# A change to a kernel

A Trainium2 kernel in Tile for eight cores. Each change is traced through the code before it is run; then its result is given, and at the end why.

## The inputs

From the reference program:

~~~python
kernel_name = 'mk_macaron_d1_jaxref_r4_bfeb35'
_drawn_inputs = setup_float32
def setup_float32(seed: int=0):
    np.random.seed(seed)
    _w = jnp.asarray
    def _L0_attn_setup():
        import jax, jax.numpy as jnp
        import numpy as np
        B, S, D = (4, 1024, 256)
        H = 16
        HD = D // H
        def feature_map(x):
            return jnp.exp(-jnp.square(x) * 0.5)
        key = jax.random.key(0)
        ks = jax.random.split(key, 9)
        s = 1.0 / np.sqrt(D)
        return {'x': jax.random.normal(ks[0], (B, S, D), dtype=jnp.float32), 'Wq': jax.random.normal(ks[1], (D, D), dtype=jnp.float32) * s, 'bq': jax.random.normal(ks[2], (D,), dtype=jnp.float32) * s, 'Wk': jax.random.normal(ks[3], (D, D), dtype=jnp.float32) * s, 'bk': jax.random.normal(ks[4], (D,), dtype=jnp.float32) * s, 'Wv': jax.random.normal(ks[5], (D, D), dtype=jnp.float32) * s, 'bv': jax.random.normal(ks[6], (D,), dtype=jnp.float32) * s, 'Wo': jax.random.normal(ks[7], (D, D), dtype=jnp.float32) * s, 'bo': jax.random.normal(ks[8], (D,), dtype=jnp.float32) * s}
    _L0_attn_in = _L0_attn_setup()
    def _L0_ffn_setup():
        import jax, jax.numpy as jnp
        import numpy as np
        CAPACITY_FACTOR = 1.25
        key = jax.random.key(0)
        k1, k2, k3, k4 = jax.random.split(key, 4)
        B, T, D, F, E = (4, 1024, 256, 1024, 8)
        s = 0.02
        return {'x': jax.random.normal(k1, (B, T, D), dtype=jnp.float32), 'wg': jax.random.normal(k2, (D, E), dtype=jnp.float32) * s, 'W1': jax.random.normal(k3, (E, D, F), dtype=jnp.float32) * s, 'b1': jnp.zeros((E, F), dtype=jnp.float32), 'W2': jax.random.normal(k4, (E, F, D), dtype=jnp.float32) * s, 'b2': jnp.zeros((E, D), dtype=jnp.float32)}
    _L0_ffn_in = _L0_ffn_setup()
    _d = {'L0_attn_x': _L0_attn_in['x'], 'L0_attn_Wq': _L0_attn_in['Wq'], 'L0_attn_bq': _L0_attn_in['bq'], 'L0_attn_Wk': _L0_attn_in['Wk'], 'L0_attn_bk': _L0_attn_in['bk'], 'L0_attn_Wv': _L0_attn_in['Wv'], 'L0_attn_bv': _L0_attn_in['bv'], 'L0_attn_Wo': _L0_attn_in['Wo'], 'L0_attn_bo': _L0_attn_in['bo'], 'L0_ffn_wg': _L0_ffn_in['wg'], 'L0_ffn_W1': _L0_ffn_in['W1'], 'L0_ffn_b1': _L0_ffn_in['b1'], 'L0_ffn_W2': _L0_ffn_in['W2'], 'L0_ffn_b2': _L0_ffn_in['b2']}
    _x0 = _d['L0_attn_x']
    _d['L0_attn_x'] = jax.random.normal(jax.random.fold_in(jax.random.key(0), 1), (8, 512, 256), dtype=_x0.dtype)
    del _x0
    return _d
def setup_float32(seed=0):
    import zlib
    import numpy as np
    out = dict(_drawn_inputs(seed))
    spreads = {'L0_ffn_b1': (0.0, 0.8), 'L0_ffn_b2': (0.0, 0.776)}
    factors = {'L0_attn_bq': 5.461,
     'L0_attn_bk': 5.699,
     'L0_attn_bo': 7.665,
     'L0_ffn_wg': 3.876,
     'L0_ffn_W1': 5.173,
     'L0_ffn_W2': 4.786}
    for name, (base, spread) in spreads.items():
        noise = np.random.default_rng([zlib.crc32(name.encode()), seed]).standard_normal(out[name].shape)
        drawn = base * np.exp(spread * noise) if base else spread * noise
        out[name] = jnp.asarray(drawn.astype(out[name].dtype))
    for name, factor in factors.items():
        out[name] = (out[name] * factor).astype(out[name].dtype)
    return out
def setup_inputs():
    return {k: jnp.asarray(v).astype(jnp.bfloat16) for k, v in setup_float32(0).items()}
~~~

## The kernel

This version passes the check below. Parts that the changes do not touch are left out, as marked.

~~~python
from concourse import bass, mybir
from concourse.replica_groups import get_dma_mask_from_physical, logical_to_physical_core_id
from concourse.libnrt import PhysicalAddress
F32 = mybir.dt.float32
BF = mybir.dt.bfloat16
FP = mybir.dt.float16
I32 = mybir.dt.int32
ACT = mybir.ActivationFunctionType
ALU = mybir.AluOpType
AX = mybir.AxisListType
ENG = mybir.EngineType
E, D, F, T, NT, CAP = 8, 256, 1024, 512, 4, 641
W = 512
NB = 3
WF = 160
WG = 256
ORDER = [1, 2, 3, 4, 5, 6, 7, 0]
GROUP = [list(range(8))]
def input_shard_spec():
    return {"L0_attn_x": (("core_a", "core_b", "hbm"), None, None)}
def kernel(tc, ins, outs):
    nc = tc.nc
    x = ins["L0_attn_x"]
    out = outs[0]
    PE, SC, V, G = nc.tensor, nc.scalar, nc.vector, nc.gpsimd
    with (
        tc.sbuf_pool(name="const", bufs=1) as cp,
        tc.sbuf_pool(name="wk", bufs=1) as wk,
        tc.sbuf_pool(name="hp", bufs=2) as hp,
        tc.manual_schedule(engines={ENG.PE, ENG.Activation, ENG.DVE, ENG.Pool}),
    ):
        psum = {}
        def open_psum(name):
            psum["cm"] = tc.psum_pool(name=name, bufs=1)
            psum["pool"] = psum["cm"].__enter__()
        def close_psum():
            psum["cm"].__exit__(None, None, None)
        def bank(shape, dt, name):
            return psum["pool"].tile(shape, dt, name=name, tag="b", bufs=8)
        def bank2(name, tag="b"):
            return psum["pool"].tile([128, W], F32, name=name, tag=tag, bufs=2)
        def bank_pair(name):
            return psum["pool"].tile([128, 2, W], F32, name=name, tag="p", bufs=2)
        def fbank(name):
            return bank([128, W], F32, name)
        open_psum("ps1")
        x_sb = wk.tile([128, NT, D], BF, name="x_sb", tag="x_sb")
        xin = x[0].rearrange("(t p) d -> p t d", p=128)
        nc.sync.dma_start(out=x_sb[:, 0:2, :], in_=xin[:, 0:2, :])
        SC.dma_start(out=x_sb[:, 2:4, :], in_=xin[:, 2:4, :])
        wg_sb = cp.tile([128, 2, E], BF, name="wg_sb")
        SC.dma_start(out=wg_sb[:], in_=ins["L0_ffn_wg"].rearrange("(p k) e -> p k e", k=2))
        rows = cp.tile([128, 128], BF, name="rows")
        V.memset(rows[64:128, :], 0.0)
        rows2 = cp.tile([8, D], BF, name="rows2")
        ones2 = cp.tile([128, D], FP, name="ones2")
        V.memset(ones2[:], 1.0)
        ones = ones2[:, 0:128]
        brow = cp.tile([128, 4, D], BF, name="brow")
        V.memset(brow[:].rearrange("p a b -> p (a b)").bitcast(F32), 0.0)
        w1_sb = [cp.tile([128, 2, F], BF, name=f"w1_{e}") for e in range(E)]
        w2_sb = [cp.tile([128, 8, D], BF, name=f"w2_{e}") for e in range(E)]
        wa = {n: cp.tile([128, 2, D], BF, name="wa_" + n) for n in "qkvo"}
        def load_w1(e):
            src = ins["L0_ffn_W1"][e].rearrange("(p k) f -> p k f", k=2)
            for k in range(2):
                nc.sync.dma_start(out=w1_sb[e][:, k, :], in_=src[:, k, :])
        def load_w2(e):
            src = ins["L0_ffn_W2"][e].rearrange("(f p) d -> p f d", p=128)
            for k in range(2):
                nc.sync.dma_start(out=w2_sb[e][:, 4 * k : 4 * k + 4, :], in_=src[:, 4 * k : 4 * k + 4, :])
        load_w1(ORDER[0])
        for j in range(E):
# ... lines 74 to 86 left out
        cm0 = cp.tile([128, D], BF, name="cm0")
        V.memset(cm0[:], -1.0 / D)
        eps = cp.tile([128, 1], F32, name="eps")
        V.memset(eps[:], 1e-5)
        idf = cp.tile([128, 128], FP, name="idf")
        G.affine_select(out=idf[:], in_=ones, pattern=[[-1, 128]], compare_op=ALU.is_equal,
                        fill=0.0, base=0, channel_multiplier=1)
        desc = cp.tile([128, 1, E], F32, name="desc")
        G.iota(desc[:, 0, :], pattern=[[-1, E]], base=E, channel_multiplier=0, allow_small_or_imprecise_dtypes=True)
        tri = cp.tile([128, 128], FP, name="tri")
        G.affine_select(out=tri[:], in_=ones, pattern=[[1, 128]], compare_op=ALU.is_gt,
                        fill=0.0, base=0, channel_multiplier=-1)
        base_f = cp.tile([128, 1, E], F32, name="base_f")
        G.iota(base_f[:, 0, :], pattern=[[W, E]], base=-2048 - W, channel_multiplier=0, allow_small_or_imprecise_dtypes=True)
        G.memset(base_f[:, 0, 0:1], (E - 1) * W - 2048.0)
        cmat = cp.tile([128, 2, D + 2], BF, name="cmat")
# ... lines 103 to 106 left out
        iota = cp.tile([128, E, W], FP, name="iota")
        G.iota(iota[:, :, 0:WF], pattern=[[W, E], [1, WF]], base=-2048, channel_multiplier=0,
               allow_small_or_imprecise_dtypes=True)
        tri8 = cp.tile([128, 8, 8], F32, name="tri8")
        G.affine_select(out=tri8[:], in_=ones2[:, 0:64].rearrange("p (a b) -> p a b", b=8),
                        pattern=[[1, 8], [-1, 8]], compare_op=ALU.is_gt, fill=0.0, base=0, channel_multiplier=0)
        ysta = wk.tile([128, E, 2, W], BF, name="ysta")
        G.memset(ysta[:].bitcast(F32), 0.0)
        idb = cp.tile([128, 128], BF, name="idb")
        V.tensor_copy(out=idb[:], in_=idf[:])
        yc = wk.tile([128, 2, 2 * W], BF, name="yc")
# ... lines 118 to 121 left out
        def bc(ap, shape):
            return ap.to_broadcast(shape)
        def rsqrt(dst, var, scale):
            SC.activation(out=dst, in_=var, func=ACT.Ln, bias=eps[:], scale=scale)
            SC.activation(out=dst, in_=dst, func=ACT.Exp, scale=-0.5)
        SH = [128, NT, E]
        def keep_warm(n, a):
            for i in range(n):
                PE.matmul(a, lhsT=idf[:], rhs=ones2[:], start=True, stop=True, skip_group_check=True)
        def route(lg, rstd, L):
            R = {}
            mx = wk.tile([128, NT, 1], F32, name=f"mx{L}")
            V.tensor_reduce(out=mx[:, :, 0], in_=lg, axis=AX.X, op=ALU.max)
            eq = wk.tile(SH, F32, name=f"eq{L}")
            V.tensor_tensor(out=eq[:], in0=lg, in1=bc(mx[:], SH), op=ALU.is_ge)
            V.tensor_tensor(out=eq[:], in0=eq[:], in1=bc(desc[:], SH), op=ALU.mult)
            m2 = wk.tile([128, NT, 1], F32, name=f"m2{L}")
            V.tensor_reduce(out=m2[:, :, 0], in_=eq[:], axis=AX.X, op=ALU.max)
            oh = wk.tile(SH, FP, name=f"oh{L}")
            V.tensor_tensor(out=oh[:], in0=bc(desc[:], SH), in1=bc(m2[:], SH), op=ALU.is_equal)
            step = wk.tile(SH, FP, name=f"step{L}")
# ... lines 143 to 150 left out
            if L == 2:
                upto = wk.tile(SH, FP, name="upto")
# ... lines 153 to 162 left out
            if L == 2:
                lc = wk.tile(SH, F32, name=f"lc{L}")
                V.tensor_tensor(out=lc[:], in0=lg, in1=bc(mx[:], SH), op=ALU.subtract)
                V.tensor_tensor(out=lc[:], in0=lc[:], in1=bc(rstd[:].unsqueeze(2), SH), op=ALU.mult)
                cnt = wk.tile([1, E], I32, name=f"cnt{L}")
                V.tensor_scalar(out=cnt[:], in0=pr[0:1, 0, :], scalar1=1.0, scalar2=None, op0=ALU.max)
                ohs = wk.tile(SH, F32, name=f"ohs{L}")
                V.tensor_tensor(out=ohs[:], in0=pr[:, 1 : 1 + NT, :], in1=oh[:], op=ALU.mult)
                xw = wk.tile([1, 1], I32, name=f"xw{L}")
                V.tensor_reduce(out=xw[:], in_=pr[0:1, 0, :], axis=AX.X, op=ALU.max)
                slot = wk.tile([128, NT], F32, name=f"slot{L}")
# ... lines 174 to 176 left out
            obase = wk.tile(SH, F32, name=f"obase{L}")
            V.tensor_tensor(out=obase[:], in0=oh[:], in1=bc(base_f[:], SH), op=ALU.mult)
            ob = wk.tile([128, NT], F32, name=f"ob{L}")
            V.tensor_reduce(out=ob[:], in_=obase[:], axis=AX.X, op=ALU.add)
            lc = wk.tile(SH, F32, name=f"lc{L}")
            V.tensor_tensor(out=lc[:], in0=lg, in1=bc(mx[:], SH), op=ALU.subtract)
            cnt = wk.tile([1, E], I32, name=f"cnt{L}")
            V.tensor_scalar(out=cnt[:], in0=pr[0:1, 0, :], scalar1=1.0, scalar2=None, op0=ALU.max)
            ohs = wk.tile(SH, F32, name=f"ohs{L}")
            V.tensor_tensor(out=ohs[:], in0=pr[:, 1 : 1 + NT, :], in1=oh[:], op=ALU.mult)
            xw = wk.tile([1, 1], I32, name=f"xw{L}")
            V.tensor_reduce(out=xw[:], in_=pr[0:1, 0, :], axis=AX.X, op=ALU.max)
            rk = wk.tile([128, NT], F32, name=f"rk{L}")
            V.tensor_reduce(out=rk[:], in_=ohs[:], axis=AX.X, op=ALU.add)
            slot = wk.tile([128, NT], F32, name=f"slot{L}")
            sti = wk.tile([1, E], I32, name=f"sti{L}")
            ts = wk.tile([128, 2, E], F32, name=f"ts{L}")
# ... lines 194 to 200 left out
        def starts2(R):
            ts = wk.tile([128, 2, E], F32, name="ts2")
            V.tensor_copy(out=ts[:, 0, :], in_=R["pr"][:, 0, :])
            V.tensor_copy(out=ts[:, 1, :], in_=R["pst"][:, 0, :])
            R["ts"] = ts
        def start_regs(R):
            ts = R["ts"]
            sti = wk.tile([1, 2, E], I32, name="sti2")
            V.tensor_copy(out=sti[:, 0, :], in_=ts[0:1, 1, :])
            V.tensor_scalar(out=sti[:, 1, :], in0=ts[0:1, 1, :], scalar1=ts[0:1, 0, E - 1 : E], scalar2=None, op0=ALU.add)
            R["sti"] = sti
        def load_counts(R, eng):
            _, vals = nc.values_load_multi_w_load_instructions(
                R["cnt"][:], engines=[eng], min_val=1, max_val=T,
                skip_runtime_bounds_check_because="a count of 512 one-hot rows, raised to at least 1")
            return vals
        def shapes(R, eng, nm, L):
            vals = load_counts(R, {"pe": ENG.PE, "act": ENG.Activation, "dve": ENG.DVE}[nm])
            for h in range(2):
                g = range(4 * h, 4 * h + 4)
                eng.move_shape([sreg[nm][i] for i in g], [[(1, vals[i])] for i in g])
                if nm == "pe" and L == 2:
                    eng.move_shape([sreg[nm][8 + i] for i in g], [[(0, vals[i])] for i in g])
                if nm == "act":
                    eng.move_shape([sreg[nm][8 + i] for i in g], [[(1, vals[i]), (W, NB)] for i in g])
                    if L == 2:
                        eng.move_shape([sreg[nm][16 + i] for i in g], [[(1, vals[i]), (W, 2)] for i in g])
        def softmax_terms(R, L):
            R["ex"] = wk.tile(SH, F32, name=f"ex{L}")
            SC.activation(out=R["ex"][:], in_=R["lc"][:], func=ACT.Exp)
            SC.preload_act_table(ACT.Gelu)
        def ptiles(L):
            return [(wk.tile([128, 5, W], BF, name=f"Pa{L}_{t}", tag=f"Pa{t}"),
                     wk.tile([128, 3, W], BF, name=f"Pb{L}_{t}", tag=f"Pb{t}")) for t in range(NT)]
        def pslice(P, t, es):
            return P[t][0][:, es, :] if es.stop <= 5 else P[t][1][:, es.start - 5 : es.stop - 5, :]
        def onehot(R, P, scale, es, ts=range(NT), eng=V):
            for t in ts:
                kw = dict(scalar2=scale[:, t : t + 1], op1=ALU.mult) if scale is not None else dict(scalar2=None)
                eng.tensor_scalar(out=pslice(P, t, es)[:, :, 0:WF], in0=iota[:, es, 0:WF],
                                scalar1=R["slot"][:, t : t + 1], op0=ALU.is_equal, **kw)
        def largest(R):
            _, (nmax,) = nc.values_load_multi_w_load_instructions(
                R["xw"][:], engines=[ENG.Pool], min_val=0, max_val=T,
                skip_runtime_bounds_check_because="the largest count of 512 one-hot rows")
            R["nmax"] = nmax
        def onehot_rest(R, P, scale):
            largest(R)
            nmax = R["nmax"]
            for lo, hi in ((WF, WG), (WG, W)):
                with tc.If(nmax > lo):
                    G.iota(iota[:, :, lo:hi], pattern=[[W, E], [1, hi - lo]], base=lo - 2048, channel_multiplier=0,
                           allow_small_or_imprecise_dtypes=True)
                    for t in range(NT):
                        kw = dict(scalar2=scale[:, t : t + 1], op1=ALU.mult) if scale is not None else dict(scalar2=None)
                        for es in (slice(0, 5), slice(5, 8)):
                            G.tensor_scalar(out=pslice(P, t, es)[:, :, lo:hi], in0=iota[:, es, lo:hi],
                                            scalar1=R["slot"][:, t : t + 1], op0=ALU.is_equal, **kw)
        def counts(R, L):
# ... lines 260 to 273 left out
            allc = wk.tile([128, 8, E], F32, name=f"allc{L}")
# ... lines 275 to 280 left out
        def capacity(R, L):
            mc = wk.tile([128, 8, E], F32, name=f"mc{L}")
            G.tensor_tensor(out=mc[:], in0=R["allc"][:], in1=bc(mask8[:], [128, 8, E]), op=ALU.mult)
            for n in (4, 2, 1):
                G.tensor_tensor(out=mc[:, 0:n, :], in0=mc[:, 0:n, :], in1=mc[:, n : 2 * n, :], op=ALU.add)
            if L == 2:
                G.tensor_tensor(out=mc[:, 0:1, :], in0=mc[:, 0:1, :], in1=R["ts"][:, 1:2, :], op=ALU.subtract)
            sc2 = wk.tile(SH, F32, name=f"sc2{L}")
            G.tensor_tensor(out=sc2[:], in0=R["oh"][:], in1=bc(mc[:, 0:1, :], SH), op=ALU.mult)
            for n in (4, 2, 1):
                G.tensor_tensor(out=sc2[:, :, 0:n], in0=sc2[:, :, 0:n], in1=sc2[:, :, n : 2 * n], op=ALU.add)
            gr = wk.tile([128, NT], F32, name=f"gr{L}")
            G.tensor_tensor(out=gr[:], in0=sc2[:, :, 0], in1=R["rk"][:], op=ALU.add)
            G.tensor_scalar(out=gr[:], in0=gr[:], scalar1=float(CAP), scalar2=0.5, op0=ALU.is_lt, op1=ALU.mult)
            cw = wk.tile([128, NT, 1], FP if L == 1 else F32, name=f"cw{L}")
            G.tensor_tensor(out=cw[:, :, 0], in0=R["sm"][:], in1=gr[:], op=ALU.mult)
            R["cw"] = cw
        def softmax_sum(R, L):
            comp = wk.tile([128, NT, 1], FP, name=f"comp{L}")
            if L == 2:
                cs = wk.tile([128, NT], F32, name="cs")
                V.tensor_scalar(out=cs[:], in0=R["slot"][:], scalar1=R["ts"][:, 0, E - 1 : E], scalar2=None, op0=ALU.add)
                wrap = wk.tile([128, NT], F32, name="wrap")
                V.tensor_scalar(out=wrap[:], in0=cs[:], scalar1=float(T), scalar2=-float(T), op0=ALU.is_ge, op1=ALU.mult)
                V.tensor_tensor(out=comp[:, :, 0], in0=cs[:], in1=wrap[:], op=ALU.add)
                R["comp"] = comp
                return
            sc1 = wk.tile(SH, F32, name=f"sc1{L}")
            V.tensor_tensor(out=sc1[:], in0=R["oh"][:], in1=bc(R["ts"][:, 1:2, :], SH), op=ALU.mult)
            cr = wk.tile([128, NT], F32, name=f"cr{L}")
            V.tensor_reduce(out=cr[:], in_=sc1[:], axis=AX.X, op=ALU.add)
            V.tensor_tensor(out=comp[:, :, 0], in0=cr[:], in1=R["rk"][:], op=ALU.add)
            R["comp"] = comp
            softmax_norm(R, L)
        def softmax_norm(R, L):
            sm = wk.tile([128, NT], F32, name=f"sm{L}")
            V.tensor_reduce(out=sm[:], in_=R["ex"][:], axis=AX.X, op=ALU.add)
            V.reciprocal(out=sm[:], in_=sm[:])
            R["sm"] = sm
        def row_of(col, name):
            pc = fbank("p" + name)[:] if name[-1] != "2" else bank2("p" + name)[:]
            for t in range(NT):
                PE.matmul(pc[:, t * 128 : (t + 1) * 128], lhsT=col[:, t, :].to_broadcast([128, 128]), rhs=idf[:],
                          start=True, stop=True, skip_group_check=True)
            r = wk.tile([128, T], FP, name=name, tag=name[:-1])
            SC.copy(out=r[:], in_=pc)
            return r
        def comp_rows(R, L):
            R["cb"] = row_of(R["comp"], f"compb{L}")
            R["PT"] = wk.tile([128, NT, T], FP, name="PT", tag="PT")
        def match(R, eng, cs):
            for c in cs:
                eng.tensor_scalar(out=R["PT"][:, c, :], in0=R["cb"][:], scalar1=pcol[:, c : c + 1], scalar2=None,
                                  op0=ALU.is_equal)
        def cw_rows(R, L):
            R["cwb"] = row_of(R["cw"], f"cwb{L}")
        def weigh(R, cs):
            for c in cs:
                V.tensor_tensor(out=R["PT"][:, c, :], in0=R["PT"][:, c, :], in1=R["cwb"][:], op=ALU.mult)
        def experts(R, P, scale, xl, L, hooks):
            spe, sdv = sreg["pe"], sreg["dve"]
            sac, sac4 = sreg["act"][0:8], sreg["act"][8:16]
            xg, h, psx, psy = {}, {}, {}, {}
            hook = lambda *key: hooks.get(key, lambda: None)()
            def gather_mm(j):
                e = ORDER[j]
                for k in range(2):
                    psx[e, k] = fbank(f"psx{L}_{e}_{k}")
                    for t in range(NT):
                        PE.matmul(psx[e, k][:].shape_from_register(spe[e]), lhsT=xl(t, k),
                                  rhs=pslice(P, t, slice(j, j + 1))[:, 0, :].shape_from_register(spe[e]), start=(t == 0), stop=(t == NT - 1))
            def gather_ev(j):
                e = ORDER[j]
                xg[e] = hp.tile([128, 2, W], BF, name=f"xg{L}_{e}", tag="xg", bufs=3)
                for k in range(2):
                    V.tensor_copy(out=xg[e][:, k, :].shape_from_register(sdv[e]),
                                  in_=psx[e, k][:].shape_from_register(sdv[e]))
            def up(j, pr_):
                e = ORDER[j]
                if e not in h:
                    h[e] = hp.tile([128, 8, W], BF, name=f"h{L}_{e}", tag="h")
                    h[e, 1] = hp.tile([128, NB, W], FP, name=f"hb{L}_{e}", tag="hb")
                for f in (2 * pr_, 2 * pr_ + 1):
                    ps = fbank(f"psh{L}_{e}_{f}")
                    for k in range(2):
                        PE.matmul(ps[:].shape_from_register(spe[e]), lhsT=w1_sb[e][:, k, f * 128 : (f + 1) * 128],
                                  rhs=xg[e][:, k, :].shape_from_register(spe[e]), start=(k == 0), stop=(k == 1))
                    if f < NB:
                        V.tensor_scalar(out=h[e, 1][:, f, :].shape_from_register(sdv[e]),
                                        in0=ps[:].shape_from_register(sdv[e]), scalar1=b1c(e, f), scalar2=None,
                                        op0=ALU.add)
                    else:
                        SC.activation(out=h[e][:, f, :].shape_from_register(sac[e]),
                                      in_=ps[:].shape_from_register(sac[e]), func=ACT.Gelu, bias=b1c(e, f))
            def up_last(j):
                e = ORDER[j]
                SC.activation(out=h[e][:, 0:NB, :].shape_from_register(sac4[e]),
                              in_=h[e, 1][:].shape_from_register(sac4[e]), func=ACT.Gelu)
            def down(j, f):
                e = ORDER[j]
                if f == FO[0]:
                    psy[e] = [fbank(f"psy{L}_{e}_{k}") for k in range(2)]
                for k in range(2):
                    PE.matmul(psy[e][k][:].shape_from_register(spe[e]), lhsT=w2_sb[e][:, f, k::2],
                              rhs=h[e][:, f, :].shape_from_register(spe[e]), start=(f == FO[0]), stop=(f == FO[-1]))
            def down_ev(j):
                e = ORDER[j]
                last = j == E - 1
                for k in range(2):
                    dst = yc[:, k, 0:W] if last else ysta[:, e, k, :]
                    if last and k == 1:
                        SC.activation(out=dst.shape_from_register(sac[e]), in_=psy[e][k][:].shape_from_register(sac[e]),
                                      func=ACT.Identity, bias=b2c(e, k))
                    else:
                        V.tensor_scalar(out=dst.shape_from_register(sdv[e]), in0=psy[e][k][:].shape_from_register(sdv[e]),
                                        scalar1=b2c(e, k), scalar2=None, op0=ALU.add)
                if not last:
                    G.tensor_copy(out=yc[:, :, bass.ds(R["start"][e], WF)], in_=ysta[:, e, :, 0:WF])
                if j == E - 2:
                    with tc.If(R["nmax"] > WF):
                        for u in ORDER[:-1]:
                            G.tensor_copy(out=yc[:, :, bass.ds(R["start"][u], W)], in_=ysta[:, u, :, :])
            FO = [3, 0, 1, 2, 4, 5, 6, 7]
            PO = [0, 2, 1, 3]
# ... lines 405 to 421 left out
            for e in range(E):
                if e + 1 < E:
                    for p in PO:
                        up(e + 1, p)
                    up_last(e + 1)
                if e + 2 == E:
                    SC.preload_act_table_set("natural_log_exp_and_others")
                if 1 < e < E - 1:
                    keep_warm(4, bank([128, D], F32, f"warme{e}")[:])
                for f in FO:
                    down(e, f)
                if e + 3 < E:
# ... lines 434 to 439 left out
        def experts2(R, xl, hooks):
            spe, sdv, sac = sreg["pe"], sreg["dve"], sreg["act"]
            h, psy, pair = {}, {}, {}
            hook = lambda *key: hooks.get(key, lambda: None)()
            P = [wk.tile([128, T], BF, name=f"P2_{t}", tag=f"Pa{t}") for t in range(NT)]
            xg = [wk.tile([128, 2, W], BF, name=f"xg2_{e}", tag=f"Pb{e}") if e < NT else
                  hp.tile([128, 2, W], BF, name=f"xg2_{e}", tag="xg", bufs=3) if e < E - 1 else
                  wk.tile([128, 2, W], BF, name=f"xg2_{e}", tag="x_sb") for e in range(E)]
            def up(e, f):
                if e not in h:
                    h[e] = hp.tile([128, 8, W], BF, name=f"h2_{e}", tag="h")
                    h[e, 1] = hp.tile([128, NB, W], FP, name=f"hb2_{e}", tag="hb")
                if f >= 4:
                    if f % 2 == 0:
                        pair[e] = bank_pair(f"psp2_{e}_{f}")
                    ps = pair[e][:, f % 2, :]
                    PE.matmul(ps.shape_from_register(spe[e]), lhsT=rows[:],
                              rhs=idb[:, 8 * e + f : 8 * e + f + 1].to_broadcast([128, W]).shape_from_register(spe[8 + e]),
                              start=True, stop=False)
                else:
                    ps = bank2(f"psh2_{e}_{f}")[:]
                for k in range(2):
                    PE.matmul(ps.shape_from_register(spe[e]), lhsT=w1_sb[e][:, k, f * 128 : (f + 1) * 128],
                              rhs=xg[e][:, k, :].shape_from_register(spe[e]), start=(k == 0 and f < 4), stop=(k == 1))
                if f >= 4:
                    if f % 2:
                        SC.activation(out=h[e][:, f - 1 : f + 1, :].shape_from_register(sac[16 + e]),
                                      in_=pair[e][:].shape_from_register(sac[16 + e]), func=ACT.Gelu)
                elif f < NB:
                    V.tensor_scalar(out=h[e, 1][:, f, :].shape_from_register(sdv[e]),
                                    in0=ps.shape_from_register(sdv[e]), scalar1=b1c(e, f), scalar2=None, op0=ALU.add)
                else:
                    SC.activation(out=h[e][:, f, :].shape_from_register(sac[e]),
                                  in_=ps.shape_from_register(sac[e]), func=ACT.Gelu, bias=b1c(e, f))
            def up_last(e):
                SC.activation(out=h[e][:, 0:NB, :].shape_from_register(sac[8 + e]),
                              in_=h[e, 1][:].shape_from_register(sac[8 + e]), func=ACT.Gelu)
            def down(e, f):
                if f == FO[0]:
                    psy[e] = [bank2(f"psy2_{e}_{k}", "y" if e < E - 1 else "b") for k in range(2)]
                for k in range(2):
                    PE.matmul(psy[e][k][:].shape_from_register(spe[e]), lhsT=w2_sb[e][:, f, k::2],
                              rhs=h[e][:, f, :].shape_from_register(spe[e]), start=(f == FO[0]), stop=(f == FO[-1]))
            def down_ev(e):
                last = e == E - 1
                for k in range(2):
                    dst = (yc[:, k, 0:W] if last else ysta[:, e, k, :])
                    if last and k == 1:
                        SC.activation(out=dst.shape_from_register(sac[e]), in_=psy[e][k][:].shape_from_register(sac[e]),
                                      func=ACT.Identity, bias=b2c(e, k))
                    else:
                        V.tensor_scalar(out=dst.shape_from_register(sdv[e]),
                                        in0=psy[e][k][:].shape_from_register(sdv[e]), scalar1=b2c(e, k),
                                        scalar2=None, op0=ALU.add)
                if e < E - 2:
                    G.tensor_copy(out=yc[:, :, bass.ds(R["out"][e], WF)], in_=ysta[:, e, :, 0:WF])
                elif e == E - 2:
                    for k in range(2):
                        V.tensor_copy(out=yc[:, k, bass.ds(R["vout"], WF)], in_=ysta[:, e, k, 0:WF])
                    with tc.If(R["vmax"] > WF):
                        V.tensor_copy(out=yc[:, :, bass.ds(R["vout"], W)], in_=ysta[:, e, :, :])
                if e == E - 3:
                    with tc.If(R["nmax"] > WF):
                        for u in range(E - 2):
                            G.tensor_copy(out=yc[:, :, bass.ds(R["out"][u], W)], in_=ysta[:, u, :, :])
            UO = [4, 5, 0, 1, 6, 7, 2, 3]
            FO = [4, 5, 6, 7, 3, 0, 1, 2]
            starts2(R)
            for t in range(NT):
                V.tensor_scalar(out=P[t][:], in0=iota[:, 4, :], scalar1=R["slot"][:, t : t + 1],
# ... lines 510 to 512 left out
            open_psum("ps2")
            psx = [bank2(f"psx{k}", "y") for k in range(2)]
            for t in range(NT):
                for k in range(2):
                    PE.matmul(psx[k][:], lhsT=xl(t, k), rhs=P[t][:], start=(t == 0), stop=(t == NT - 1))
            shapes(R, V, "dve", 2)
            V.tensor_tensor(out=mean2[:], in0=mean2[:], in1=x3c[:, :, D : D + 1], op=ALU.add)
            for t in range(NT):
                uncentre(t)
            V.tensor_copy(out=xg[0][:, 0, :].shape_from_register(sdv[0]), in_=psx[0][:].shape_from_register(sdv[0]))
            SC.activation(out=xg[0][:, 1, :].shape_from_register(sac[0]), in_=psx[1][:].shape_from_register(sac[0]),
                          func=ACT.Identity)
            V.tensor_copy(out=xgc[:, 0, 0:T], in_=psx[0][:])
            SC.copy(out=xgc[:, 1, 0:T], in_=psx[1][:])
            counts(R, 2)
            with tc.If(R["nmax"] > WF):
                for e in range(1, E):
                    G.tensor_copy(out=xg[e][:, :, WF:W], in_=xgc[:, :, bass.ds(R["start"][e] + WF, W - WF)])
            for e in range(1, E):
                G.tensor_copy(out=xg[e][:, :, 0:WF], in_=xgc[:, :, bass.ds(R["start"][e], WF)])
            for f in UO:
                up(0, f)
            up_last(0)
            hook("first")
            for e in range(E):
                ups = [lambda f=f: up(e + 1, f) for f in UO] if e + 1 < E else []
                downs = [lambda f=f: down(e, f) for f in FO]
                order = "uuuuu" + "du" * 3 + "ddddd" if e else "dddd" + "uuuu" + "ud" * 4
                for c in order:
                    if c == "d":
                        downs.pop(0)()
                    elif ups:
                        ups.pop(0)()
                    if len(ups) == 2 and c == "u":
                        hook(e)
                if e + 1 < E:
                    up_last(e + 1)
                if e > 2:
                    keep_warm(1 if e < E - 1 else 3, bank2(f"warme2{e}")[:, 0:D])
                down_ev(e)
        pidv = nc.partition_id([ENG.SP, ENG.Activation])
        xT = wk.tile([128, 2, T], BF, name="xT")
        pst = [bank([128, T], BF, f"pst{k}") for k in range(2)]
        for k in range(2):
            for t in range(NT):
                PE.transpose(out=pst[k][:, t * 128 : (t + 1) * 128], in_=x_sb[:, t, k::2], identity=idb[:])
        st1 = wk.tile([128, NT, 6], F32, name="st1")
        mv1 = wk.tile([128, NT, 2], F32, name="mv1")
        for t in range(2):
            V.bn_stats(out=st1[:, t, :], in_=x_sb[:, t, :])
        V.tensor_copy(out=xT[:, 0, :], in_=pst[0][:])
        SC.copy(out=xT[:, 1, :], in_=pst[1][:])
        psl = bank([128, 2 * NT, E], F32, "psl1")
        for k in range(2):
            PE.matmul(psl[:, NT, :], lhsT=ones, rhs=wg_sb[:, k, :], start=(k == 0), stop=(k == 1),
                      skip_group_check=True)
        for k2 in range(2):
            for k in range(2):
                PE.matmul(psl[:, NT + 1 + k2, :], lhsT=cmat[:, k, k2:D:2], rhs=wg_sb[:, k, :], start=(k == 0),
                          stop=(k == 1), skip_group_check=True)
        for t in range(NT):
            for k in range(2):
                PE.matmul(psl[:, t, :], lhsT=xT[:, k, t * 128 : (t + 1) * 128], rhs=wg_sb[:, k, :],
                          start=(k == 0), stop=(k == 1), skip_group_check=True)
        for t in range(2, NT):
            V.bn_stats(out=st1[:, t, :], in_=x_sb[:, t, :])
        for t in range(NT):
            V.bn_aggr(out=mv1[:, t, :], in_=st1[:, t, :])
        wgs = cp.tile([128, 1, E], F32, name="wgs")
        V.tensor_copy(out=wgs[:, 0, :], in_=psl[:, NT, :])
        lg1 = wk.tile(SH, F32, name="lg1")
        V.tensor_tensor(out=lg1[:], in0=bc(mv1[:, :, 0:1], SH), in1=bc(wgs[:], SH), op=ALU.mult)
        V.tensor_tensor(out=lg1[:], in0=psl[:, 0:NT, :], in1=lg1[:], op=ALU.subtract)
        wgc = cp.tile([128, 2, E], FP, name="wgc")
        rstd1 = wk.tile([128, NT], F32, name="rstd1")
        rsqrt(rstd1[:], mv1[:, :, 1], 1.0)
        nb1 = wk.tile([128, NT], F32, name="nb1")
        V.scalar_tensor_tensor(out=nb1[:], in0=mv1[:, :, 0], scalar=-1.0, in1=rstd1[:], op0=ALU.mult, op1=ALU.mult)
        xn1 = wk.tile([128, NT, D], FP, name="xn1", tag="xn")
# ... lines 592 to 599 left out
        cols = cp.tile([128, 80], F32, name="cols")
        def bias_cols():
            psb = bank([128, 80], BF, "psb")
            PE.transpose(out=psb[:, 0:64], in_=rows[0:64, :], identity=idb[0:64, 0:64])
            for k in range(2):
                PE.transpose(out=psb[:, 64 + 8 * k : 72 + 8 * k], in_=rows2[:, k::2], identity=idb[0:8, 0:8])
            V.tensor_copy(out=cols[:], in_=psb[:])
        b1c = lambda e, f: cols[:, 8 * e + f : 8 * e + f + 1]
        b2c = lambda e, k: cols[:, 64 + 8 * k + e : 65 + 8 * k + e]
        onehot_rest(R1, P1, None)
        mask8 = cp.tile([128, 8, 1], F32, name="mask8")
        G.tensor_copy(out=mask8[:], in_=tri8[:, bass.ds(pid, 1), :].rearrange("p a b -> p b a"))
        pcol = cp.tile([128, NT], F32, name="pcol")
# ... lines 613 to 616 left out
        xgc = wk.tile([128, 2, 2 * W], BF, name="xgc")
        G.memset(xgc[:].bitcast(F32), 0.0)
        bd1 = cp.tile([128, 8, 16], FP, name="bd1")
        bdo = cp.tile([128, 8, 16], FP, name="bdo")
        G.affine_select(out=bd1[:], in_=ones.rearrange("p (a b) -> p a b", b=16), pattern=[[-16, 8], [0, 16]],
                        compare_op=ALU.is_ge, fill=0.0, base=0, channel_multiplier=1)
        G.affine_select(out=bdo[:], in_=bd1[:], pattern=[[16, 8], [0, 16]],
                        compare_op=ALU.is_ge, fill=0.0, base=15, channel_multiplier=-1)
        HT = T // 2
# ... lines 626 to 628 left out
        def a_bias(i, js):
            for j in js:
                pq[i, j] = bank([128, 2, HT], F32, f"pqkv{j}{i}")
                for m in range(2):
                    PE.matmul(pq[i, j][:, m, :], lhsT=brow[:, j, m * 128 : (m + 1) * 128], rhs=ones2[:],
                              start=(m == 0), stop=False, skip_group_check=True)
        def residual1():
            for i in range(2):
                a = bank([128, 2, HT], F32, f"accc{i}")
                for k2 in range(2):
                    for k in range(2):
                        PE.matmul(a[:, k2, :], lhsT=cmat[:, k, k2:D:2], rhs=xT[:, k, hs[i]],
                                  start=(k == 0 and k2 == 0), stop=False, skip_group_check=True)
                accc.append(a)
# ... lines 643 to 650 left out
        ysc = wk.tile([128, NT, D + 2], BF, name="ysc", tag="ysc")
# ... lines 652 to 658 left out
        sq = [hp.tile([128, 2, HT], BF, name=f"sqx{i}", tag="sq") for i in range(2)]
        lnv = [hp.tile([128, HT], F32, name=f"lnv{i}", tag="lnv", bufs=1) for i in range(2)]
        rb = [hp.tile([128, 1, HT], FP, name=f"rb{i}", tag="rb") for i in range(2)]
        c2 = [hp.tile([128, 2, HT], BF, name=f"c2{i}", tag="sq2") for i in range(2)]
        xn2 = [hp.tile([128, 2, HT], FP, name=f"xn2{i}", tag="xn2") for i in range(2)]
        s4 = [hp.tile([128, 4, HT], FP, name=f"s4{i}", tag="s4") for i in range(2)]
        vb = [hp.tile([128, 2, HT], BF, name=f"vb{i}", tag="vb") for i in range(2)]
        eqk = {}
        qv = [hp.tile([128, 2, HT], BF, name=f"qv{i}", tag="qv") for i in range(2)]
        x3b = wk.tile([128, 2, T], BF, name="x3b")
        def a_accc(i, ks=(0, 1)):
            for k in ks:
                for c in range(NT):
                    PE.matmul(accc[i][:, k, :], lhsT=ysc[:, c, k:D:2], rhs=R1["PT"][:, c, hs[i]], start=False,
                              stop=(c == NT - 1), skip_group_check=True)
        def a_sq(i):
            SC.activation(out=sq[i][:], in_=accc[i][:], func=ACT.Square)
            V.tensor_copy(out=c2[i][:], in_=accc[i][:])
        def a_var(i):
            pvar[i] = bank([128, HT], F32, f"pvar{i}")
            for k in range(2):
                PE.matmul(pvar[i][:], lhsT=ones, rhs=sq[i][:, k, :], start=(k == 0), stop=(k == 1),
                          skip_group_check=True)
        def a_norm(i):
            SC.activation(out=lnv[i][:], in_=pvar[i][:], func=ACT.Ln, bias=eps[:], scale=1.0 / D)
            SC.activation(out=rb[i][:, 0, :], in_=lnv[i][:], func=ACT.Exp, scale=-0.5)
            V.tensor_tensor(out=xn2[i][:], in0=c2[i][:], in1=bc(rb[i][:], [128, 2, HT]), op=ALU.mult)
        def a_proj(i, j):
            for k in range(2):
                for m in range(2):
                    PE.matmul(pq[i, j][:, m, :], lhsT=wa["qkv"[j]][:, k, m * 128 : (m + 1) * 128],
                              rhs=xn2[i][:, k, :], start=False, stop=(k == 1), skip_group_check=True)
            if j < 2:
                SC.activation(out=s4[i][:, 2 * j : 2 * j + 2, :], in_=pq[i, j][:], func=ACT.Square)
        def a_v(i):
            (V.tensor_copy if i == 0 else SC.copy)(out=vb[i][:], in_=pq[i, 2][:])
        def a_add(i):
            V.tensor_tensor(out=s4[i][:, 0:2, :], in0=s4[i][:, 0:2, :], in1=s4[i][:, 2:4, :], op=ALU.add)
        def a_exp(i):
            eqk[i] = hp.tile([128, 2, HT], FP, name=f"eqk{i}", tag="sq2")
            SC.activation(out=eqk[i][:], in_=s4[i][:, 0:2, :], func=ACT.Exp, scale=-0.5)
        def a_co(i):
            pco[i] = bank([128, 2, HT], F32, f"pco{i}")
            for m in range(2):
                PE.matmul(pco[i][:, m, :], lhsT=bdo[:].rearrange("p a b -> p (a b)"), rhs=eqk[i][:, m, :],
                          start=True, stop=True, skip_group_check=True)
            for m in range(2):
                V.tensor_tensor(out=qv[i][:, m, :], in0=pco[i][:, m, :], in1=vb[i][:, m, :], op=ALU.mult)
        def a_bo(i):
            for k in range(2):
                PE.matmul(accc[i][:, k, :], lhsT=brow[:, 3, k::2], rhs=ones2[:], start=False, stop=False,
                          skip_group_check=True)
        def a_wo(i):
            for m in range(2):
                for k in range(2):
                    PE.matmul(accc[i][:, k, :], lhsT=wa["o"][:, m, k::2], rhs=qv[i][:, m, :], start=False,
                              stop=(m == 1), skip_group_check=True)
            SC.copy(out=x3b[:, :, hs[i]], in_=accc[i][:])
        psl2 = {}
        pcs = {}
        ssq = wk.tile([128, NT], F32, name="ssq")
        def ln3(i):
            if i == 0:
                psl2[0] = bank([128, NT, E], F32, "psl2")
            for t in (2 * i, 2 * i + 1):
                for k in range(2):
                    PE.matmul(psl2[0][:, t, :], lhsT=x3b[:, k, t * 128 : (t + 1) * 128], rhs=wgc[:, k, :],
                              start=(k == 0), stop=(k == 1), skip_group_check=True)
            for t in (2 * i, 2 * i + 1):
                pcs[t] = bank([128, D + 2], F32, f"pcs{t}")
                for k in range(2):
                    PE.matmul(pcs[t][:], lhsT=x3b[:, k, t * 128 : (t + 1) * 128], rhs=cmat[:, k, :],
                              start=(k == 0), stop=(k == 1), skip_group_check=True)
        def ln3_sq(i):
            if i == 0:
                psl2["junk"] = hp.tile([128, NT, D], BF, name="junk", tag="s4")
            junk = psl2["junk"]
            for t in (2 * i, 2 * i + 1):
                SC.activation(out=junk[:, t, :], in_=pcs[t][:, 0:D], func=ACT.Square, accum_out=ssq[:, t : t + 1])
        def ln3_ev(i):
            for t in (2 * i, 2 * i + 1):
                SC.copy(out=x3c[:, t, :], in_=pcs[t][:])
# ... lines 741 to 769 left out
        for t in range(NT):
            for c in range(NT):
                PE.matmul(pmean[:, t : t + 1], lhsT=R1["PT"][:, c, t * 128 : (t + 1) * 128], rhs=ysc[:, c, D : D + 1],
                          start=(c == 0), stop=(c == NT - 1), skip_group_check=True)
        mean2 = wk.tile([128, NT, 1], F32, name="mean2")
        V.tensor_tensor(out=mean2[:, :, 0], in0=pmean[:], in1=mv1[:, :, 0], op=ALU.add)
        a_wo(0)
        a_wo(1)
        ln3(0)
        ln3_sq(0)
        x3c = wk.tile([128, NT, D + 2], BF, name="x3c")
        ln3(1)
        rstd3 = wk.tile([128, NT], F32, name="rstd3")
        ln3_sq(1)
        rsqrt(rstd3[:], ssq[:], 1.0 / D)
        R2 = route(psl2[0][:], rstd3, 2)
        ln3_ev(0)
        ln3_ev(1)
        softmax_terms(R2, 2)
        largest(R2)
        keep_warm(8, bank([128, D], F32, "warm3")[:])
        shapes(R2, PE, "pe", 2)
        shapes(R2, SC, "act", 2)
        x3m = wk.tile([128, NT, D], FP, name="x3m", tag="xn")
        def uncentre(t):
            V.tensor_scalar(out=x3m[:, t, :], in0=x3c[:, t, 0:D], scalar1=mean2[:, t, :], scalar2=None, op0=ALU.add)
        experts2(R2, lambda t, k: x3c[:, t, k:D:2],
                 {("first",): lambda: (softmax_sum(R2, 2), softmax_norm(R2, 2)),
                  (0,): lambda: capacity(R2, 2), (1,): lambda: comp_rows(R2, 2),
                  (2,): lambda: match(R2, G, [0]), (3,): lambda: match(R2, G, [1]),
                  (4,): lambda: match(R2, G, [2]), (5,): lambda: match(R2, G, [3])})
        ys = wk.tile([128, NT, D], BF, name="ys", tag="ysc")
        for c in range(NT):
            pt = (bank_pair(f"pt{c}")[:, 0, :] if c < 2 else bank2(f"pt{c}")[:]).bitcast(BF)[:, 0:D].rearrange("p (k a) -> p k a", k=2)
            for k in range(2):
                PE.transpose(out=pt[:, k, :], in_=yc[:, k, c * 128 : (c + 1) * 128], identity=idb[:])
            eng = V.tensor_copy if c % 2 == 0 else SC.copy
            eng(out=ys[:, c, :].rearrange("p (a k) -> p k a", k=2), in_=pt)
        fin = [wk.tile([128, D], BF, name=f"fin{t}") for t in range(NT)]
        every = [wk.tile([128, E, D], BF, name=f"every{t}", tag=f"Pa{t}") for t in range(NT)]
        po = [bank_pair(f"po{t}")[:, 0, 0:D] for t in range(2)] + [bank2(f"po{t}", "y")[:, 0:D] for t in range(2, 4)]
        keep_warm(1, po[3])
        for t in range(NT):
            for c in range(NT):
                PE.matmul(po[t], lhsT=R2["PT"][:, c, t * 128 : (t + 1) * 128], rhs=ys[:, c, :], start=(c == 0),
                          stop=(c == NT - 1), skip_group_check=True)
            V.scalar_tensor_tensor(out=fin[t][:], in0=po[t], scalar=R2["cw"][:, t, :], in1=x3m[:, t, :],
                                   op0=ALU.mult, op1=ALU.add)
        close_psum()
        with tc.collective(replica_groups=GROUP, shared_outs=[v[:, :, 0:D] for v in every], sems=NT) as cc:
            for arm in tc.SwitchCoreId([ENG.Pool], n=128):
                r = arm.logical % 8
                first = arm.logical - r
                phys = [logical_to_physical_core_id(first + i, arm.node_id_4) for i in range(8)]
                dst = PhysicalAddress.from_phys(phys[0])
                masks = [get_dma_mask_from_physical(p, phys[0]) for p in phys]
                for t in range(NT if r else 0):
                    cc.remote_dma(every[t][:, r, 0:D], fin[t][:], remote_sem=cc.sems[t], pid=dst.pnc,
                                  routing_id=dst.rid, dma_engine_mask=masks[r])
                if r == 0:
                    cc.wait_entry_barrier(synchronizes=[v[:, :, 0:D] for v in every])
# ... lines 831 to 839 left out
~~~

## The check

Each version is built for the chip and then run in the instruction-level simulator with its race detector on. The run must end, and the outputs must be finite and agree with the reference within bounds. A version can fail by a data race, a semaphore race, a deadlock, NaN or inf, wrong values, a read of memory that it has not written, or a refusal by the build. The simulator fills memory that was never written with NaN and refuses most reads of bytes that still belong to an earlier tile. Tile gives a tile its slot at its first write; tiles of one tag take their slots in the order in which the code first writes them, while other ready work may be reordered; a deadlock over slots is found when the kernel is built.

## Change 1, to the kernel above

~~~diff
--- before.py
+++ after.py
@@ -37,10 +37,10 @@
             psum["cm"].__exit__(None, None, None)
         def bank(shape, dt, name):
             return psum["pool"].tile(shape, dt, name=name, tag="b", bufs=8)
-        def bank2(name, tag="b"):
+        def bank2(name, tag="y"):
             return psum["pool"].tile([128, W], F32, name=name, tag=tag, bufs=2)
         def bank_pair(name):
-            return psum["pool"].tile([128, 2, W], F32, name=name, tag="p", bufs=2)
+            return psum["pool"].tile([128, 2, W], F32, name=name, tag="p", bufs=3)
         def fbank(name):
             return bank([128, W], F32, name)
         open_psum("ps1")
@@ -448,48 +448,35 @@
             def up(e, f):
                 if e not in h:
                     h[e] = hp.tile([128, 8, W], BF, name=f"h2_{e}", tag="h")
-                    h[e, 1] = hp.tile([128, NB, W], FP, name=f"hb2_{e}", tag="hb")
-                if f >= 4:
-                    if f % 2 == 0:
-                        pair[e] = bank_pair(f"psp2_{e}_{f}")
-                    ps = pair[e][:, f % 2, :]
-                    PE.matmul(ps.shape_from_register(spe[e]), lhsT=rows[:],
-                              rhs=idb[:, 8 * e + f : 8 * e + f + 1].to_broadcast([128, W]).shape_from_register(spe[8 + e]),
-                              start=True, stop=False)
-                else:
-                    ps = bank2(f"psh2_{e}_{f}")[:]
+                if f % 2 == 0:
+                    pair[e] = bank_pair(f"psh2_{e}_{f}")
+                ps = pair[e][:, f % 2, :]
+                PE.matmul(ps.shape_from_register(spe[e]), lhsT=rows[:],
+                          rhs=idb[:, 8 * e + f : 8 * e + f + 1].to_broadcast([128, W]).shape_from_register(spe[8 + e]),
+                          start=True, stop=False)
                 for k in range(2):
                     PE.matmul(ps.shape_from_register(spe[e]), lhsT=w1_sb[e][:, k, f * 128 : (f + 1) * 128],
-                              rhs=xg[e][:, k, :].shape_from_register(spe[e]), start=(k == 0 and f < 4), stop=(k == 1))
-                if f >= 4:
-                    if f % 2:
-                        SC.activation(out=h[e][:, f - 1 : f + 1, :].shape_from_register(sac[16 + e]),
-                                      in_=pair[e][:].shape_from_register(sac[16 + e]), func=ACT.Gelu)
-                elif f < NB:
-                    V.tensor_scalar(out=h[e, 1][:, f, :].shape_from_register(sdv[e]),
-                                    in0=ps.shape_from_register(sdv[e]), scalar1=b1c(e, f), scalar2=None, op0=ALU.add)
-                else:
-                    SC.activation(out=h[e][:, f, :].shape_from_register(sac[e]),
-                                  in_=ps.shape_from_register(sac[e]), func=ACT.Gelu, bias=b1c(e, f))
-            def up_last(e):
-                SC.activation(out=h[e][:, 0:NB, :].shape_from_register(sac[8 + e]),
-                              in_=h[e, 1][:].shape_from_register(sac[8 + e]), func=ACT.Gelu)
+                              rhs=xg[e][:, k, :].shape_from_register(spe[e]), start=False, stop=(k == 1))
+                if f % 2:
+                    SC.activation(out=h[e][:, f - 1 : f + 1, :].shape_from_register(sac[16 + e]),
+                                  in_=pair[e][:].shape_from_register(sac[16 + e]), func=ACT.Gelu)
             def down(e, f):
                 if f == FO[0]:
-                    psy[e] = [bank2(f"psy2_{e}_{k}", "y" if e < E - 1 else "b") for k in range(2)]
-                for k in range(2):
-                    PE.matmul(psy[e][k][:].shape_from_register(spe[e]), lhsT=w2_sb[e][:, f, k::2],
+                    py = bank_pair(f"psy2_{e}") if e == E - 1 else None
+                    psy[e] = [bank2(f"psy2_{e}_{k}", "y")[:] if py is None else py[:, k, :] for k in range(2)]
+                for k in range(2):
+                    PE.matmul(psy[e][k].shape_from_register(spe[e]), lhsT=w2_sb[e][:, f, k::2],
                               rhs=h[e][:, f, :].shape_from_register(spe[e]), start=(f == FO[0]), stop=(f == FO[-1]))
             def down_ev(e):
                 last = e == E - 1
                 for k in range(2):
                     dst = (yc[:, k, 0:W] if last else ysta[:, e, k, :])
                     if last and k == 1:
-                        SC.activation(out=dst.shape_from_register(sac[e]), in_=psy[e][k][:].shape_from_register(sac[e]),
+                        SC.activation(out=dst.shape_from_register(sac[e]), in_=psy[e][k].shape_from_register(sac[e]),
                                       func=ACT.Identity, bias=b2c(e, k))
                     else:
                         V.tensor_scalar(out=dst.shape_from_register(sdv[e]),
-                                        in0=psy[e][k][:].shape_from_register(sdv[e]), scalar1=b2c(e, k),
+                                        in0=psy[e][k].shape_from_register(sdv[e]), scalar1=b2c(e, k),
                                         scalar2=None, op0=ALU.add)
                 if e < E - 2:
                     G.tensor_copy(out=yc[:, :, bass.ds(R["out"][e], WF)], in_=ysta[:, e, :, 0:WF])
@@ -502,8 +489,7 @@
                     with tc.If(R["nmax"] > WF):
                         for u in range(E - 2):
                             G.tensor_copy(out=yc[:, :, bass.ds(R["out"][u], W)], in_=ysta[:, u, :, :])
-            UO = [4, 5, 0, 1, 6, 7, 2, 3]
-            FO = [4, 5, 6, 7, 3, 0, 1, 2]
+            UO = FO = list(range(8))
             starts2(R)
             for t in range(NT):
                 V.tensor_scalar(out=P[t][:], in0=iota[:, 4, :], scalar1=R["slot"][:, t : t + 1],
@@ -532,7 +518,6 @@
                 G.tensor_copy(out=xg[e][:, :, 0:WF], in_=xgc[:, :, bass.ds(R["start"][e], WF)])
             for f in UO:
                 up(0, f)
-            up_last(0)
             hook("first")
             for e in range(E):
                 ups = [lambda f=f: up(e + 1, f) for f in UO] if e + 1 < E else []
@@ -545,10 +530,8 @@
                         ups.pop(0)()
                     if len(ups) == 2 and c == "u":
                         hook(e)
-                if e + 1 < E:
-                    up_last(e + 1)
-                if e > 2:
-                    keep_warm(1 if e < E - 1 else 3, bank2(f"warme2{e}")[:, 0:D])
+                if e == E - 1:
+                    keep_warm(3, bank_pair("warme2")[:, 0, 0:D])
                 down_ev(e)
         pidv = nc.partition_id([ENG.SP, ENG.Activation])
         xT = wk.tile([128, 2, T], BF, name="xT")
@@ -796,8 +779,8 @@
         experts2(R2, lambda t, k: x3c[:, t, k:D:2],
                  {("first",): lambda: (softmax_sum(R2, 2), softmax_norm(R2, 2)),
                   (0,): lambda: capacity(R2, 2), (1,): lambda: comp_rows(R2, 2),
-                  (2,): lambda: match(R2, G, [0]), (3,): lambda: match(R2, G, [1]),
-                  (4,): lambda: match(R2, G, [2]), (5,): lambda: match(R2, G, [3])})
+                  (2,): lambda: match(R2, V, [0]), (3,): lambda: match(R2, V, [1]),
+                  (4,): lambda: match(R2, V, [2]), (5,): lambda: match(R2, V, [3])})
         ys = wk.tile([128, NT, D], BF, name="ys", tag="ysc")
         for c in range(NT):
             pt = (bank_pair(f"pt{c}")[:, 0, :] if c < 2 else bank2(f"pt{c}")[:]).bitcast(BF)[:, 0:D].rearrange("p (k a) -> p k a", k=2)
~~~

### Trace

1. The diff, in order.
 - `bank2` default tag goes from "b" to "y", still `bufs=2`. `bank_pair` ("p", two banks each) goes from 2 to 3 slots.
 - `up` in `experts2`: every f now uses a pair from "p", with a bias matmul from `rows`/`idb`. The `hb` tile, the DVE bias add, the single-bank Gelu and `up_last` go.
 - `down`: `psy` for e < 7 is two "y" tiles; for e = 7 it is one pair. `down_ev` drops the `[:]`.
 - `UO = FO = list(range(8))`.
 - Calls to `up_last` go. The per-expert `keep_warm` becomes one at e = 7, on a pair.
 - `match` for layer 2 moves from Pool to DVE.
 - Not in the diff but moved by the new default: `row_of` for a name ending in "2", and `pt2`, `pt3`.

2. PSUM space in pool `ps2`. Each bank holds 512 fp32. Before: "b" 2 + "y" 2 + "p" 2 x 2 = 8 banks. After: "y" 2 + "p" 3 x 2 = 8 banks, provided nothing printed still asks for "b". `bank` and `fbank` use "b", but in `experts2` and the tail the printed calls are `bank2` and `bank_pair` only. `counts(R, 2)` is partly left out and stays undecided. The printed sum fits the eight banks exactly.

3. Bias by matmul for f = 0..3. `lhsT=rows[:]` is [128,128], and the moving operand is column `8 * e + f` of the identity, broadcast. The product is row 8e+f of `rows` laid over the output partitions. For e = 0, f = 0 this is row 0; for e = 7, f = 7, row 63. `bias_cols` transposes `rows[0:64, :]` into `cols[:, 0:64]`, and `b1c` takes column 8e+f, so the row chosen is the same bias as before. Rows 64 to 127 are cleared by `V.memset(rows[64:128, :], 0.0)`, so no unwritten value enters. The zero-step shapes `sreg[nm][8 + i]` are set for "pe" and L == 2 for all eight experts.

4. Do the two halves of a pair spoil each other's accumulation? Each half is W = 512 fp32, 2048 bytes, one bank. The PSUM page of the Trainium skill says that `first_mm` clears only the bank that contains the output. Bias with `start=True`, then k = 0 and 1 with `start=False`, is one group per bank. No clearing crosses halves.

5. Gelu over pairs: at f = 1, 3, 5, 7 the activation covers `h[e][:, f - 1 : f + 1, :]` with shape `sac[16 + e]`, that is `[(1, vals[i]), (W, 2)]`. With UO = 0..7 an even f always opens the pair just before its odd f, so `pair[e]` is the right tile. All eight planes of `h` are written, with four Gelus per expert. `hb` has no reader left in `experts2`.

6. Slots of "p" during `up`. up(0) opens pairs at f = 0, 2, 4, 6. The fourth takes the first slot, which is free after the Gelu at f = 1; that Gelu depends only on matmuls already issued. The interleaved trips have the same form. Nothing waits on later work.

7. Slots of "y", first trips. `psx[0]` and `psx[1]` fill both slots; their readers are the copies to `xg[0]` and `xgc`, all before the loop. At e = 0, order "dddd"+"uuuu"+"ud"*4: down(0, 0) first writes `psy2_0_0` and `psy2_0_1`, waiting on those copies. hook(0) runs when two ups remain and is `capacity`, Pool work without PSUM. `down_ev(0)` reads and so frees both tiles after the last down.

8. e = 1, order "uuuuu" + "du"*3 + "ddddd", by hand.
 - u x 5: up(2, 0..4); `ups` goes from 8 to 3.
 - d: down(1, 0). `f == FO[0]`, since FO[0] is now 0, so two "y" tiles are made, and the two matmuls with `start=True` write them. Both "y" slots are now taken.
 - u: up(2, 5); `ups` is 2 and c is "u", so `hook(1)` runs.
 - hook(1) is `comp_rows(R2, 2)`, which calls `row_of(R["comp"], "compb2")`. The name ends in "2", so `pc` is `bank2("pcompb2")`, now tag "y".

9. Can `pcompb2` get a slot there? It is a third tile on a two-slot tag. The older two are `psy2_1_0` and `psy2_1_1`. Each is released only after all its accessors, and these include the matmuls of down(1, 1) through down(1, 7), the last with `stop=(f == FO[-1])`, and then the two DVE reads `in0=psy[e][k]...` of `down_ev(1)`. All of those are written after the hook: six ds follow the pending u/d steps and the tail "ddddd", making seven downs in all.

10. Step 9's tally, made exact: after the hook the order left is "dudu" + "ddddd", which is 2 + 5 = 7 downs, f = 1..7. They are PE matmuls, as are the four matmuls of `row_of` on `pcompb2`.

11. Could the later downs go first on PE? The kernel opens `tc.manual_schedule(engines={ENG.PE, ENG.Activation, ENG.DVE, ENG.Pool})`, so PE work is kept as written. The `row_of` matmul then stands ahead of down(1, 1). The cycle: the `pcompb2` matmul waits for a "y" release; the release waits for `down_ev(1)`; `down_ev(1)` waits for down(1, 7); down(1, 7) stands behind the `pcompb2` matmul on PE. No engine outside this ring can break it. A reordering scheduler could step past, but the manual schedule names PE.

12. Did the earlier code have this ring? There `pcompb2` was on "b", where the other tiles at that point were `psh2_2_f`. Those are read by DVE or ScalarE work that follows directly on matmuls already issued, and `psy` for e = 1 sat alone on "y". The new default tag is what joins the two.

13. Remaining places, in brief. At e = 7, `psy2_7` takes one pair and `warme2` another; up(7)'s Gelus have their matmuls earlier, so slots free up. `pt0`, `pt1` and `po[0:2]` follow `down_ev(7)` on "p". `pt2`, `pt3` take "y" after `down_ev(6)`, and `po[2:4]` take them after the copies to `ys`. None adds a ring.

14. `match` on DVE: reads `cb` (fp16 SBUF, written by `SC.copy` in `row_of`) and `pcol`, writes `PT`. All operands are in SBUF and `tensor_scalar` is a DVE operation. The four calls cover c = 0..3, and the PE reads of `PT` come after the loop. It would be sound if hook(1) completed.

15. Weighing. The arithmetic, shapes and bank total hold in the printed lines. The certain fault is the slot cycle at e = 1 on tag "y": three tiles live on two slots, with the release behind the waiter in PE order. It arises when slots are given, so the build should report it before any value is computed. The forecast is a deadlock; the residual doubt is whether the manual schedule holds PE strictly to the written order.

Verdict before the run: it deadlocks (chance of passing: 5 in 100).

### Result

The version deadlocked.

~~~text
concourse.bass_interp.DeadlockException: Deadlock detected!
Tile pcompb2_1759 (needed by I-1760, InstMatmult from kernel.py::323) is waiting for a slot of tag 'y' of pool 'ps2' (bufs=2); all of that tag's slots are held by psy2_1_0_1751, psy2_1_1_1752.
If the tiles on a line above must be live at the same time, raise bufs= for their tag or give some of them another tag.
Core 0, ins I-1761, InstMatmult from kernel.py::323 deadlocked waiting for instruction I-1760, InstMatmult from kernel.py::323 to start in instruction I-1761
Core 0, ins I-1762, InstMatmult from kernel.py::323 deadlocked waiting for instruction I-1760, InstMatmult from kernel.py::323 to start in instruction I-1762
Core 0, ins I-1765, InstTensorCopy from kernel.py::326 deadlocked waiting for instruction I-1763, InstMatmult from kernel.py::323 to complete in instruction I-1765
Core 0, ins I-1765, InstTensorCopy from kernel.py::326 deadlocked waiting for instruction I-1760, InstMatmult from kernel.py::323 to complete in instruction I-1765
Core 0, ins I-1765, InstTensorCopy from kernel.py::326 deadlocked waiting for instruction I-1761, InstMatmult 
~~~

## Trying a fix

Steps 8 to 11 found this: `pcompb2` is the `bank2` tile in `row_of`, refused on tag "y" while `psy2_1_0` and `psy2_1_1` hold both slots. It needs a slot freed without `down_ev(1)`; "p" supplies one. `pt2` and `pt3` follow all `psy2` reads, so they may stay.

~~~diff
--- before.py
+++ after.py
@@ -319,5 +319,5 @@
             R["sm"] = sm
         def row_of(col, name):
-            pc = fbank("p" + name)[:] if name[-1] != "2" else bank2("p" + name)[:]
+            pc = fbank("p" + name)[:] if name[-1] != "2" else bank_pair("p" + name)[:, 0, :]
             for t in range(NT):
                 PE.matmul(pc[:, t * 128 : (t + 1) * 128], lhsT=col[:, t, :].to_broadcast([128, 128]), rhs=idf[:],
~~~

At `hook(1)` the earlier pairs on "p" belong to `up(2, 0)` to `up(2, 5)`, and all their Gelus are already written, so `pcompb2` waits on nothing behind it. Its reader `SC.copy` follows at once, ahead of `up(2, 6)`. The half used is one bank of 512 fp32, and the pool stays at eight banks. The left-out lines of `counts` and the tail were never reached by the first run, which is the residual risk. Chance of passing: 88 in 100.

The patched version passed the check.

The run confirms that `pcompb2` finds a slot on "p" and that the rest of the change passes with it; the patched version was not run on a chip. The forecast says that `counts` was "never reached by the first run", but `counts(R, 2)` is written before the loop, ahead of `hook(1)`. The patch cures the fault and keeps the whole change. `pcompb2` now occupies a two-bank pair and uses one bank.

## Why change 1 failed

The rule that decides the case is that a tile takes its slot at its first write, and that a slot passes on only after the last use of the tile in it. The text of the check gives the first half; the message shows the second, with both slots of "y" still held by `psy2_1_0` and `psy2_1_1`. `manual_schedule` names PE, so a matmul that waits for a slot also holds back every matmul written after it.

Before the change `pcompb2` was on "b". The other tiles there at that point, `psh2_2_f` with f below 4, are read by operations that need only matmuls already issued, while the two `psy` tiles had "y" to themselves.

On a chip. The build stops while the instructions are being ordered, so no program exists and nothing reaches a chip.

The trace in hindsight. The forecast was right, and by the true cause: steps 8 to 11 hold and decide the case. One count is false: step 9 says "six ds follow the pending u/d steps and the tail", where "dudu" plus "ddddd" gives 2 + 5 = 7 downs, as step 10 has it. Step 9 also counts the two DVE reads among the accessors of each `psy` tile; each tile has one of them, and the ring closes with that one.

The message settles the doubt left in step 15: PE held the written order. Step 2 left `counts(R, 2)` open because its lines are left out; the patched version shows that the pool of two "y" tiles and three pairs of "p" builds.

To carry over. When a default pool tag changes, list every caller that takes the default, including helpers reached through hooks, and at each call's place in the engine order check whether a slot of the new tag can be released without work queued behind that call.
